# Two stacked gated recurrences over chunked sequences with projections and residual

A Trainium2 kernel in raw Bass, and a series of changes to it. Each change is traced through the code, then its result is given.

The sequence is cut into chunks of 16 steps, and `iterations` runs layer 0 on chunk `c` while layer 1 runs on chunk `c - 2`. In each step the tensor engine multiplies the small states `h0`, `rh` and `h1` by streamed weights into PSUM banks, one 32-partition quadrant per `g`; the vector engine turns the banks into SBUF and does the gate arithmetic, and the scalar engine computes the sigmoids and tanhs. Whole-chunk products for the input projection, the output of layer 0 and the input of layer 1 are spread over the steps by `Y_PRODUCTS`, `P0_PRODUCTS` and `P1_PRODUCTS` and turned at fixed steps. The GPSIMD engine adds the chunk biases, forms the residuals and writes `result`, while the sync engine moves chunks to and from DRAM. Ordering between engines, and between dependent vector instructions, comes from counting semaphores compared with step numbers, chunk numbers or, in the set-up, fixed counts.

## The inputs

The reference program's inputs, by name, type and shape:

~~~text
x: float32 [2, 2048, 512]
cond_1024: float32 [2, 512]
L0_cond_Wxz: float32 [512, 512]
L0_cond_bxz: float32 [512]
L0_cond_Whz: float32 [512, 512]
L0_cond_bhz: float32 [512]
L0_cond_Wxr: float32 [512, 512]
L0_cond_bxr: float32 [512]
L0_cond_Whr: float32 [512, 512]
L0_cond_bhr: float32 [512]
L0_cond_Wxh: float32 [512, 512]
L0_cond_bxh: float32 [512]
L0_cond_Whh: float32 [512, 512]
L0_cond_bhh: float32 [512]
L0_cond_Whq: float32 [512, 512]
L0_cond_bhq: float32 [512]
L1_cond_w_W: float32 [1024, 1024]
L1_cond_w_b: float32 [1024]
L1_cond_wx_W: float32 [512, 512]
L1_cond_wx_b: float32 [512]
L1_cond_wh_W: float32 [512, 512]
L1_cond_wh_b: float32 [512]
~~~

## The kernel

This version passes the check below.

~~~python
import numpy as np
from contextlib import ExitStack
import concourse.bass as bass
from concourse import mybir
P = 128
Q = 32
G = P // Q
def gated_recurrences(nc: bass.Bass, x_t, h_init, w_x0, w_rz, w_h, w_y, w_x1, w_fow, bias, out_t):
    fp32 = mybir.dt.float32
    ALU = mybir.AluOpType
    ACT = mybir.ActivationFunctionType
    CHUNKS, _, J, TS, B = x_t.shape
    JB = J * B
    assert TS * B == Q and J * Q == P and CHUNKS >= 5
    Y_PRODUCTS = {0: 6, 1: 5, 2: 5}
    P0_PRODUCTS = {3: 3, 4: 3, 5: 3, 6: 3, 7: 2, 8: 2}
    P1_PRODUCTS = {9: 3, 10: 3, 11: 3, 12: 3, 13: 2, 14: 2}
    assert all(sum(n.values()) == J * G for n in (Y_PRODUCTS, P0_PRODUCTS, P1_PRODUCTS))
    Y_TURN, P0_TURN, P1_TURN = 3, 9, 15
    X1_STEP = 4
    ctx = ExitStack()
    with ctx:
        def sb(name, shape):
            return ctx.enter_context(nc.sbuf_tensor(name, shape, fp32))
        def ps(name):
            return ctx.enter_context(nc.psum_tensor(name, [P, 512], fp32))
        def sem(name):
            return ctx.enter_context(nc.semaphore(name))
        wx0 = sb("wx0", [P, J, G, 3 * P])
        wrz = sb("wrz", [P, J, G, 2 * P])
        wh = sb("wh", [P, J, G, P])
        wy = sb("wy", [P, J, G, P])
        wx1 = sb("wx1", [P, J, G, 3 * P])
        wfow = sb("wfow", [P, J, G, 3 * P])
        biases = sb("biases", [P, 11, J])
        gate_bias0 = sb("gate_bias0", [P, 3, J])
        chunk_bias0 = sb("chunk_bias0", [P, 3 * J, Q])
        chunk_bias1 = sb("chunk_bias1", [P, 3 * J, Q])
        chunk_bias_y = sb("chunk_bias_y", [P, J, Q])
        hidden_bias = sb("hidden_bias", [P, J, B])
        h_first = sb("h_first", [P, J, B])
        x_in = sb("x_in", [P, J, Q])
        x_res = sb("x_res", [P, J, Q])
        h0_seq = sb("h0_seq", [P, J, Q])
        h0_last = sb("h0_last", [P, J, Q])
        y_t = sb("y_t", [P, J, Q])
        y_res = sb("y_res", [P, J, Q])
        x1 = sb("x1", [P, J, Q])
        x1_here = sb("x1_here", [P, J, Q])
        result = sb("result", [P, J, Q])
        next0 = sb("next0", [P, 3 * J, Q])
        next1 = sb("next1", [P, 3 * J, Q])
        proj0 = sb("proj0", [P, 3 * J, Q])
        proj1 = sb("proj1", [P, 3 * J, Q])
        h0 = sb("h0", [P, J, B])
        rz_t = sb("rz_t", [P, 2 * J, Q])
        h_t = sb("h_t", [P, J, Q])
        r_pre = sb("r_pre", [P, J, B])
        z_pre = sb("z_pre", [P, J, B])
        h_pre = sb("h_pre", [P, J, B])
        r = sb("r", [P, J, B])
        z = sb("z", [P, J, B])
        z_not = sb("z_not", [P, J, B])
        rh = sb("rh", [P, J, B])
        cand0 = sb("cand0", [P, J, B])
        kept0 = sb("kept0", [P, J, B])
        new0 = sb("new0", [P, J, B])
        h1 = sb("h1", [P, J, B])
        fow_t = sb("fow_t", [P, 3 * J, Q])
        fo_pre = sb("fo_pre", [P, 2 * J, B])
        fo = sb("fo", [P, 2 * J, B])
        o_not = sb("o_not", [P, J, B])
        hid = sb("hid", [P, J, B])
        gated = sb("gated", [P, J, B])
        mem = sb("mem", [P, J, B])
        cand1 = sb("cand1", [P, J, B])
        kept1 = sb("kept1", [P, J, B])
        new1 = sb("new1", [P, J, B])
        bank_rz, bank_h, bank_fow = ps("bank_rz"), ps("bank_h"), ps("bank_fow")
        bank_y, bank_p0, bank_p1 = ps("bank_y"), ps("bank_p0"), ps("bank_p1")
        consts_in = sem("consts_in")
        banks_cleared, biases_made = sem("banks_cleared"), sem("biases_made")
        x_in_loaded, x_res_loaded = sem("x_in_loaded"), sem("x_res_loaded")
        result_free = sem("result_free")
        y_mm, y_turned, y_res_done, x1_ready = sem("y_mm"), sem("y_turned"), sem("y_res_done"), sem("x1_ready")
        p0_mm, p0_turned, proj0_ready = sem("p0_mm"), sem("p0_turned"), sem("proj0_ready")
        p1_mm, p1_turned, proj1_ready = sem("p1_mm"), sem("p1_turned"), sem("proj1_ready")
        h0_last_ready, x1_here_ready = sem("h0_last_ready"), sem("x1_here_ready")
        rz_mm, h_mm = sem("rz_mm"), sem("h_mm")
        r_turned, r_summed, r_done = sem("r_turned"), sem("r_summed"), sem("r_done")
        z_turned, z_summed, z_done = sem("z_turned"), sem("z_summed"), sem("z_done")
        rh_done = sem("rh_done")
        h_turned, h_summed, cand0_done = sem("h_turned"), sem("h_summed"), sem("cand0_done")
        new0_done, h0_done, h0_kept = sem("new0_done"), sem("h0_done"), sem("h0_kept")
        fow_mm, fo_turned, w_turned = sem("fow_mm"), sem("fo_turned"), sem("w_turned")
        fo_summed, fo_done = sem("fo_summed"), sem("fo_done")
        hid_done, gated_done, mem_done = sem("hid_done"), sem("gated_done"), sem("mem_done")
        cand1_done, kept1_done, new1_done = sem("cand1_done"), sem("kept1_done"), sem("new1_done")
        h1_done, result_done = sem("h1_done"), sem("result_done")
        WEIGHTS = [(wx0, w_x0), (wrz, w_rz), (wh, w_h), (wy, w_y), (wx1, w_x1), (wfow, w_fow)]
        weights_in = [sem(f"{n}_in") for n in ("wx0", "wrz", "wh", "wy", "wx1", "wfow")]
        block = ctx.enter_context(nc.Block())
        def iterations(eng, body):
            body(0, True, False, False, True)
            body(1, True, False, True, True)
            with eng.Fori(2, CHUNKS) as c:
                body(c, True, True, True, True)
            body(CHUNKS, False, True, True, False)
            body(CHUNKS + 1, False, True, False, False)
        def turned(t, first, count):
            return t[:, first:first + count, 0:B]
        def columns(t, u, first=0, count=J):
            return t[:, first:first + count, u * B:(u + 1) * B]
        @block.sync
        def _(eng):
            def chunk_of(t, c):
                return t[bass.ds(c, 1)].rearrange("a p j t b -> p (a j) (t b)")
            eng.dma_start(x_in[:], chunk_of(x_t, 0)).then_inc(x_in_loaded, 16)
            eng.dma_start(biases[:], bias).then_inc(consts_in, 16)
            eng.dma_start(h_first[:], h_init).then_inc(consts_in, 16)
            eng.sem_inc(result_free, 16)
            for (to, of), there in zip(WEIGHTS, weights_in):
                eng.dma_start(to[:], of).then_inc(there, 16)
            eng.dma_start(x_res[:], chunk_of(x_t, 0)).then_inc(x_res_loaded, 16)
            def load_in(c, of):
                eng.wait_ge(p0_mm, c)
                eng.dma_start(x_in[:], chunk_of(x_t, of)).then_inc(x_in_loaded, 16)
            def load_res(c):
                eng.wait_ge(x1_ready, c)
                eng.dma_start(x_res[:], chunk_of(x_t, c)).then_inc(x_res_loaded, 16)
            def store(c):
                eng.wait_ge(result_done, (c + 1) * TS + 1)
                eng.dma_start(chunk_of(out_t, c), result[:]).then_inc(result_free, 16)
            load_in(1, 1)
            load_in(2, 2)
            load_res(1)
            load_in(3, 3)
            with eng.Fori(2, CHUNKS - 2) as c:
                load_res(c)
                load_in(c + 2, c + 2)
                store(c - 2)
            load_res(CHUNKS - 2)
            load_in(CHUNKS, CHUNKS - 1)
            store(CHUNKS - 4)
            load_res(CHUNKS - 1)
            for c in range(CHUNKS - 3, CHUNKS):
                store(c)
            eng.wait_ge(result_free, 16 * CHUNKS + 16)
            eng.wait_ge(x_in_loaded, 16 * CHUNKS + 16)
        @block.tensor
        def _(eng):
            BLOCKS = [(k, g) for k in range(J) for g in range(G)]
            def product(w, state, bank, blocks):
                rows, n = state.shape[2], w.shape[3]
                for k, g in blocks:
                    last = nc.tensor.matmul(bank[Q * g:Q * g + rows, 0:n], state[:, k, :], w[:, k, g, :],
                                            start=(k == 0), stop=(k == J - 1), skip_group_check=True)
                return last
            def part(counts, u):
                first = sum(n for v, n in counts.items() if v < u)
                n = counts.get(u, 0)
                return BLOCKS[first:first + n], n and first == 0, n and first + n == len(BLOCKS)
            def chunk_products(c, u, behind, ahead):
                blocks, begins, ends = part(Y_PRODUCTS, u)
                if behind and blocks:
                    if begins:
                        eng.wait_ge(h0_last_ready, c)
                    last = product(wy, h0_last, bank_y, blocks)
                    if ends:
                        last.then_inc(y_mm, 1)
                blocks, begins, ends = part(P0_PRODUCTS, u)
                if ahead and blocks:
                    if begins:
                        eng.wait_ge(x_in_loaded, (c + 2) * 16)
                    last = product(wx0, x_in, bank_p0, blocks)
                    if ends:
                        last.then_inc(p0_mm, 1)
                blocks, begins, ends = part(P1_PRODUCTS, u)
                if behind and blocks:
                    if begins:
                        eng.wait_ge(x1_ready, c)
                    last = product(wx1, x1, bank_p1, blocks)
                    if ends:
                        last.then_inc(p1_mm, 1)
            def iteration(c, layer0, layer1, behind, ahead):
                for u in range(TS):
                    if layer0:
                        eng.wait_ge(h0_done, c * TS + (u + 1))
                        product(wrz, h0, bank_rz, BLOCKS).then_inc(rz_mm, 1)
                    chunk_products(c, u, behind, ahead)
                    if layer1:
                        eng.wait_ge(h1_done, (c - 2) * TS + (u + 1))
                        product(wfow, h1, bank_fow, BLOCKS[:J * G // 2])
                    if layer0:
                        eng.wait_ge(rh_done, c * TS + (u + 1))
                        product(wh, rh, bank_h, BLOCKS).then_inc(h_mm, 1)
                    if layer1:
                        product(wfow, h1, bank_fow, BLOCKS[J * G // 2:]).then_inc(fow_mm, 1)
            eng.wait_ge(weights_in[0], 16)
            eng.wait_ge(x_in_loaded, 16)
            product(wx0, x_in, bank_p0, BLOCKS).then_inc(p0_mm, 1)
            eng.wait_ge(banks_cleared, 3)
            for there in weights_in[1:]:
                eng.wait_ge(there, 16)
            iterations(eng, iteration)
        @block.scalar
        def _(eng):
            def iteration(c, layer0, layer1, behind, ahead):
                for u in range(TS):
                    if layer0:
                        step = c * TS + (u + 1)
                        eng.wait_ge(r_summed, step)
                        nc.scalar.activation(r[:], r_pre[:], ACT.Sigmoid).then_inc(r_done, 1)
                        eng.wait_ge(z_summed, step)
                        nc.scalar.activation(z[:], z_pre[:], ACT.Sigmoid)
                        nc.scalar.activation(z_not[:], z_pre[:], ACT.Sigmoid, scale=-1.0).then_inc(z_done, 1)
                        eng.wait_ge(h_summed, step)
                        nc.scalar.activation(cand0[:], h_pre[:], ACT.Tanh).then_inc(cand0_done, 1)
                        eng.wait_ge(h0_done, step + 1)
                        nc.scalar.activation(columns(h0_seq, u), h0[:], ACT.Copy).then_inc(h0_kept, 1)
                        if u == TS - 1:
                            eng.wait_ge(h0_kept, step + 1)
                            nc.scalar.activation(h0_last[:], h0_seq[:], ACT.Copy).then_inc(h0_last_ready, 1)
                    if layer1:
                        step = (c - 2) * TS + (u + 1)
                        eng.wait_ge(fo_summed, step)
                        nc.scalar.activation(fo[:], fo_pre[:], ACT.Sigmoid).then_inc(fo_done, 1)
                        nc.scalar.activation(o_not[:], fo_pre[:, J:2 * J, :], ACT.Sigmoid, scale=-1.0)
                        eng.wait_ge(mem_done, step)
                        nc.scalar.activation(cand1[:], mem[:], ACT.Tanh).then_inc(cand1_done, 1)
            eng.sem_inc(h0_kept, 1)
            iterations(eng, iteration)
        @block.vector
        def _(eng):
            def flat(t):
                return t.rearrange("p j c -> p (j c)")
            def turn(to, bank, first, count):
                return nc.vector.transpose(flat(to[:, first:first + count, :]), bank[:, first * Q:(first + count) * Q])
            def set_up():
                for bank in (bank_rz, bank_h, bank_fow):
                    nc.vector.memset(bank[:], 0.0).then_inc(banks_cleared, 1)
                eng.wait_ge(consts_in, 32)
                nc.vector.tensor_copy(h0[:], h_first[:]).then_inc(h0_done, 1)
                nc.vector.tensor_copy(h1[:], h_first[:]).then_inc(h1_done, 1)
                nc.vector.tensor_tensor(gate_bias0[:], biases[:, 0:3, :], biases[:, 3:6, :], ALU.add).then_inc(biases_made, 1)
                for to, of in ((chunk_bias_y, biases[:, 6, :]), (hidden_bias, biases[:, 10, :]),
                               (chunk_bias1, biases[:, 7:10, :].rearrange("p m j -> p (m j)"))):
                    nc.vector.tensor_copy(to[:], of.unsqueeze(2).to_broadcast(list(to.shape))).then_inc(biases_made, 1)
                eng.wait_ge(biases_made, 4)
                of = gate_bias0[:].rearrange("p m j -> p (m j)")
                nc.vector.tensor_copy(chunk_bias0[:], of.unsqueeze(2).to_broadcast([P, 3 * J, Q])).then_inc(biases_made, 1)
            def chunk_turns(c, u, behind, ahead):
                if behind and u == Y_TURN:
                    eng.wait_ge(y_mm, c)
                    turn(y_t, bank_y, 0, J).then_inc(y_turned, 1)
                if ahead and u == P0_TURN:
                    eng.wait_ge(p0_mm, c + 2)
                    turn(next0, bank_p0, 0, 3 * J).then_inc(p0_turned, 1)
                if behind and u == P1_TURN:
                    eng.wait_ge(p1_mm, c)
                    turn(next1, bank_p1, 0, 3 * J).then_inc(p1_turned, 1)
            def iteration(c, layer0, layer1, behind, ahead):
                for u in range(TS):
                    if layer0:
                        step = c * TS + (u + 1)
                        eng.wait_ge(rz_mm, step)
                        turn(rz_t, bank_rz, 0, J).then_inc(r_turned, 1)
                        eng.wait_ge(r_turned, step)
                        if u == 0:
                            eng.wait_ge(proj0_ready, c + 1)
                        nc.vector.tensor_tensor(r_pre[:], turned(rz_t, 0, J), columns(proj0, u), ALU.add).then_inc(r_summed, 1)
                        turn(rz_t, bank_rz, J, J).then_inc(z_turned, 1)
                        eng.wait_ge(r_done, step)
                        nc.vector.tensor_tensor(rh[:], r[:], h0[:], ALU.mult).then_inc(rh_done, 1)
                        eng.wait_ge(z_turned, step)
                        nc.vector.tensor_tensor(z_pre[:], turned(rz_t, J, J), columns(proj0, u, J), ALU.add).then_inc(z_summed, 1)
                        eng.wait_ge(z_done, step)
                        eng.wait_ge(h0_kept, step)
                        nc.vector.tensor_tensor(kept0[:], z[:], h0[:], ALU.mult)
                    chunk_turns(c, u, behind, ahead)
                    if layer0:
                        eng.wait_ge(h_mm, step)
                        turn(h_t, bank_h, 0, J).then_inc(h_turned, 1)
                        eng.wait_ge(h_turned, step)
                        nc.vector.tensor_tensor(h_pre[:], turned(h_t, 0, J), columns(proj0, u, 2 * J), ALU.add).then_inc(h_summed, 1)
                        eng.wait_ge(cand0_done, step)
                        nc.vector.tensor_tensor(new0[:], z_not[:], cand0[:], ALU.mult).then_inc(new0_done, 1)
                        eng.wait_ge(new0_done, step)
                        nc.vector.tensor_tensor(h0[:], new0[:], kept0[:], ALU.add).then_inc(h0_done, 1)
                    if layer1:
                        step = (c - 2) * TS + (u + 1)
                        eng.wait_ge(fow_mm, step)
                        turn(fow_t, bank_fow, 0, 2 * J).then_inc(fo_turned, 1)
                        eng.wait_ge(fo_turned, step)
                        if u == 0:
                            eng.wait_ge(proj1_ready, c - 1)
                        nc.vector.tensor_tensor(fo_pre[:], turned(fow_t, 0, 2 * J), columns(proj1, u, 0, 2 * J), ALU.add).then_inc(fo_summed, 1)
                        turn(fow_t, bank_fow, 2 * J, J).then_inc(w_turned, 1)
                        eng.wait_ge(w_turned, step)
                        nc.vector.tensor_tensor(hid[:], turned(fow_t, 2 * J, J), hidden_bias[:], ALU.add).then_inc(hid_done, 1)
                        eng.wait_ge(hid_done, step)
                        eng.wait_ge(fo_done, step)
                        nc.vector.tensor_tensor(gated[:], fo[:, 0:J, :], hid[:], ALU.mult).then_inc(gated_done, 1)
                        eng.wait_ge(gated_done, step)
                        nc.vector.tensor_tensor(mem[:], gated[:], columns(proj1, u, 2 * J), ALU.add).then_inc(mem_done, 1)
                        eng.wait_ge(result_done, step)
                        nc.vector.tensor_tensor(kept1[:], fo[:, J:2 * J, :], h1[:], ALU.mult).then_inc(kept1_done, 1)
                        eng.wait_ge(cand1_done, step)
                        nc.vector.tensor_tensor(new1[:], o_not[:], cand1[:], ALU.mult).then_inc(new1_done, 1)
                        eng.wait_ge(new1_done, step)
                        eng.wait_ge(kept1_done, step)
                        nc.vector.tensor_tensor(h1[:], new1[:], kept1[:], ALU.add).then_inc(h1_done, 1)
            set_up()
            eng.wait_ge(p0_mm, 1)
            turn(next0, bank_p0, 0, 3 * J).then_inc(p0_turned, 1)
            iterations(eng, iteration)
        @block.gpsimd
        def _(eng):
            def fill_proj0(c):
                eng.wait_ge(p0_turned, c + 1)
                nc.gpsimd.tensor_tensor(proj0[:], next0[:], chunk_bias0[:], ALU.add).then_inc(proj0_ready, 1)
            def iteration(c, layer0, layer1, behind, ahead):
                for u in range(TS):
                    if layer0 and u == TS - 1:
                        eng.wait_ge(h_summed, (c + 1) * TS)
                        fill_proj0(c + 1)
                    if behind and u == X1_STEP:
                        eng.wait_ge(x_res_loaded, c * 16)
                        nc.gpsimd.tensor_tensor(y_res[:], x_res[:], chunk_bias_y[:], ALU.add).then_inc(y_res_done, 1)
                        eng.wait_ge(y_res_done, c)
                        eng.wait_ge(y_turned, c)
                        nc.gpsimd.tensor_tensor(x1[:], y_res[:], y_t[:], ALU.add).then_inc(x1_ready, 1)
                    if layer1:
                        if u == 0:
                            eng.wait_ge(result_free, (c - 1) * 16)
                            eng.wait_ge(x1_here_ready, c - 1)
                        eng.wait_ge(h1_done, (c - 2) * TS + (u + 2))
                        nc.gpsimd.tensor_tensor(columns(result, u), columns(x1_here, u), h1[:], ALU.add).then_inc(result_done, 1)
                if behind:
                    eng.wait_ge(p1_turned, c)
                    nc.gpsimd.tensor_tensor(proj1[:], next1[:], chunk_bias1[:], ALU.add).then_inc(proj1_ready, 1)
                    if layer1:
                        eng.wait_ge(result_done, (c - 1) * TS + 1)
                    nc.gpsimd.tensor_tensor(x1_here[:], y_res[:], y_t[:], ALU.add).then_inc(x1_here_ready, 1)
            eng.sem_inc(result_done, 1)
            eng.wait_ge(biases_made, 5)
            fill_proj0(0)
            iterations(eng, iteration)
TS = 16
def kernel(x, cond_1024, L0_cond_Wxz, L0_cond_bxz, L0_cond_Whz, L0_cond_bhz, L0_cond_Wxr, L0_cond_bxr,
           L0_cond_Whr, L0_cond_bhr, L0_cond_Wxh, L0_cond_bxh, L0_cond_Whh, L0_cond_bhh, L0_cond_Whq,
           L0_cond_bhq, L1_cond_w_W, L1_cond_w_b, L1_cond_wx_W, L1_cond_wx_b, L1_cond_wh_W, L1_cond_wh_b):
    import concourse.bacc as bacc
    from concourse.bass_utils import run_bass_kernel_spmd
    x = np.asarray(x)
    Bt, T, C = x.shape
    J = C // P
    def features(a, axis):
        a = np.moveaxis(np.asarray(a), axis, 0)
        rest = a.shape[1:]
        a = a.reshape(G, J, Q, *rest).swapaxes(1, 2).reshape(P, J, *rest)
        return a
    def streamed(*mats):
        rows = [features(m, 0).reshape(P, J, G, P) for m in mats]
        return np.ascontiguousarray(np.concatenate(rows, axis=3))
    w_W, w_b = np.asarray(L1_cond_w_W), np.asarray(L1_cond_w_b)
    t = [np.asarray(m).T for m in (L0_cond_Whr, L0_cond_Whz, L0_cond_Whh, L0_cond_Wxr, L0_cond_Wxz, L0_cond_Wxh, L0_cond_Whq)]
    bias = [L0_cond_bxr, L0_cond_bxz, L0_cond_bxh, L0_cond_bhr, L0_cond_bhz, L0_cond_bhh, L0_cond_bhq,
            w_b[:C], w_b[C:], L1_cond_wx_b, L1_cond_wh_b]
    arrays = {
        "x_t": np.ascontiguousarray(features(x, 2).reshape(P, J, Bt, T // TS, TS).transpose(3, 0, 1, 4, 2)),
        "h_init": np.ascontiguousarray(features(cond_1024, 1)),
        "w_x0": streamed(t[3], t[4], t[5]),
        "w_rz": streamed(t[0], t[1]),
        "w_h": streamed(t[2]),
        "w_y": streamed(t[6]),
        "w_x1": streamed(w_W[:C, :C], w_W[:C, C:], np.asarray(L1_cond_wx_W)),
        "w_fow": streamed(w_W[C:, :C], w_W[C:, C:], np.asarray(L1_cond_wh_W)),
        "bias": np.ascontiguousarray(np.stack([features(b, 0) for b in bias], axis=1)),
    }
    nc = bacc.Bacc("TRN2", target_bir_lowering=False, num_devices=1)
    args = [nc.dram_tensor(n, a.shape, mybir.dt.from_np(a.dtype), kind="ExternalInput").ap() for n, a in arrays.items()]
    out = nc.dram_tensor("out_t", arrays["x_t"].shape, mybir.dt.float32, kind="ExternalOutput").ap()
    gated_recurrences(nc, *args, out)
    r = run_bass_kernel_spmd(nc, [arrays], core_ids=[0])
    got = r.results[0]["out_t"]
    got = got.transpose(4, 0, 3, 1, 2).reshape(Bt, T, G, Q, J)
    return np.ascontiguousarray(got.transpose(0, 1, 2, 4, 3).reshape(Bt, T, C))
~~~

## The check

Each version is built for the chip and then run in the instruction-level simulator with its race detector on. The run must end, and the outputs must be finite and agree with the reference within bounds. A version can fail by a data race (a PSUM bank conflict among them), a semaphore race, a deadlock, NaN or inf, wrong values, a read of memory that it has not written, or a refusal by the build. The simulator fills memory that was never written with NaN and refuses most reads of bytes that still belong to an earlier tile.

## Change 1, to the kernel above

~~~diff
--- before.py
+++ after.py
@@ -12,9 +12,10 @@
     CHUNKS, _, J, TS, B = x_t.shape
     JB = J * B
     assert TS * B == Q and J * Q == P and CHUNKS >= 5
-    Y_PRODUCTS = {0: 6, 1: 5, 2: 5}
-    P0_PRODUCTS = {3: 3, 4: 3, 5: 3, 6: 3, 7: 2, 8: 2}
-    P1_PRODUCTS = {9: 3, 10: 3, 11: 3, 12: 3, 13: 2, 14: 2}
+    Y_PRODUCTS = {0: 6, 1: 6, 2: 4}
+    P0_PRODUCTS = {2: 1, 3: 3, 4: 2, 5: 3, 6: 2, 7: 3, 8: 2}
+    P1_PRODUCTS = {9: 3, 10: 2, 11: 2, 12: 3, 13: 2, 14: 2, 15: 2}
+    FOW_FIRST = 6
     assert all(sum(n.values()) == J * G for n in (Y_PRODUCTS, P0_PRODUCTS, P1_PRODUCTS))
     Y_TURN, P0_TURN, P1_TURN = 3, 9, 15
     X1_STEP = 4
@@ -183,6 +184,8 @@
                     if ends:
                         last.then_inc(p1_mm, 1)
             def iteration(c, layer0, layer1, behind, ahead):
+                for there in weights_in[1:3] if not behind else weights_in[3:] if not layer1 else ():
+                    eng.wait_ge(there, 16)
                 for u in range(TS):
                     if layer0:
                         eng.wait_ge(h0_done, c * TS + (u + 1))
@@ -190,18 +193,16 @@
                     chunk_products(c, u, behind, ahead)
                     if layer1:
                         eng.wait_ge(h1_done, (c - 2) * TS + (u + 1))
-                        product(wfow, h1, bank_fow, BLOCKS[:J * G // 2])
+                        product(wfow, h1, bank_fow, BLOCKS[:FOW_FIRST])
                     if layer0:
                         eng.wait_ge(rh_done, c * TS + (u + 1))
                         product(wh, rh, bank_h, BLOCKS).then_inc(h_mm, 1)
                     if layer1:
-                        product(wfow, h1, bank_fow, BLOCKS[J * G // 2:]).then_inc(fow_mm, 1)
+                        product(wfow, h1, bank_fow, BLOCKS[FOW_FIRST:]).then_inc(fow_mm, 1)
             eng.wait_ge(weights_in[0], 16)
             eng.wait_ge(x_in_loaded, 16)
             product(wx0, x_in, bank_p0, BLOCKS).then_inc(p0_mm, 1)
             eng.wait_ge(banks_cleared, 3)
-            for there in weights_in[1:]:
-                eng.wait_ge(there, 16)
             iterations(eng, iteration)
         @block.scalar
         def _(eng):
@@ -236,6 +237,9 @@
                 return t.rearrange("p j c -> p (j c)")
             def turn(to, bank, first, count):
                 return nc.vector.transpose(flat(to[:, first:first + count, :]), bank[:, first * Q:(first + count) * Q])
+            def new_share(to, gate, candidate):
+                return nc.vector.scalar_tensor_tensor(out=to[:], in0=gate[:], scalar=1.0, in1=candidate[:],
+                                                      op0=ALU.subtract, op1=ALU.mult)
             def set_up():
                 for bank in (bank_rz, bank_h, bank_fow):
                     nc.vector.memset(bank[:], 0.0).then_inc(banks_cleared, 1)
~~~

The change re-spreads the chunk products over the steps, splits the `wfow` product at `FOW_FIRST`, moves the later weight waits into `iteration`, and defines an uncalled `new_share`. Two things are to be checked: whether `p1_mm` can reach `c` at step 15 before the vector engine's `P1_TURN` wait needs it, and whether each of `wrz`, `wh`, `wy`, `wx1` and `wfow` is waited for before its first matmul.

The seven entries of `P1_PRODUCTS` sum to 16, so `ends` is true at step 15, where the last of the two matmuls increments `p1_mm`. Before them the tensor engine waits for `h0_done` at `c * TS + 16`: 1 from `set_up` plus steps up to 14. It then issues the `wrz` product. The vector engine meets `eng.wait_ge(p1_mm, c)` after its `rz_mm` part and ahead of its `h_mm` wait. Between `rz_mm` and `p1_mm` the tensor engine waits on nothing, so count `c` arrives. With `layer0` false, these matmuls precede that step's `h1_done` wait.

`body(0, ...)` has `behind` false and waits on `weights_in[1:3]`, `wrz` and `wh`; `wx0` was waited for in the prologue. `body(1, ...)` waits on `weights_in[3:]` ahead of `wy` at step 0 and `wx1` at step 9, and `wfow` is first read in iteration 2. Each wait asks the full 16.

The step-2 write of `bank_p0` follows `h0_done` at `c * TS + 3`, hence `proj0_ready` and `p0_turned` at `c + 1`. The `wfow` slices hold 6 and 10 blocks.

Verdict: it passes the check.

Result: the version passed the check.

## Change 2, on top of change 1

~~~diff
--- before.py
+++ after.py
@@ -68,8 +68,10 @@
         new0 = sb("new0", [P, J, B])
         h1 = sb("h1", [P, J, B])
         fow_t = sb("fow_t", [P, 3 * J, Q])
-        fo_pre = sb("fo_pre", [P, 2 * J, B])
-        fo = sb("fo", [P, 2 * J, B])
+        f_pre = sb("f_pre", [P, J, B])
+        o_pre = sb("o_pre", [P, J, B])
+        f = sb("f", [P, J, B])
+        o = sb("o", [P, J, B])
         o_not = sb("o_not", [P, J, B])
         hid = sb("hid", [P, J, B])
         gated = sb("gated", [P, J, B])
@@ -93,8 +95,10 @@
         rh_done = sem("rh_done")
         h_turned, h_summed, cand0_done = sem("h_turned"), sem("h_summed"), sem("cand0_done")
         new0_done, h0_done, h0_kept = sem("new0_done"), sem("h0_done"), sem("h0_kept")
-        fow_mm, fo_turned, w_turned = sem("fow_mm"), sem("fo_turned"), sem("w_turned")
-        fo_summed, fo_done = sem("fo_summed"), sem("fo_done")
+        fow_mm = sem("fow_mm")
+        f_turned, f_summed, f_done = sem("f_turned"), sem("f_summed"), sem("f_done")
+        o_turned, o_summed, o_done = sem("o_turned"), sem("o_summed"), sem("o_done")
+        w_turned = sem("w_turned")
         hid_done, gated_done, mem_done = sem("hid_done"), sem("gated_done"), sem("mem_done")
         cand1_done, kept1_done, new1_done = sem("cand1_done"), sem("kept1_done"), sem("new1_done")
         h1_done, result_done = sem("h1_done"), sem("result_done")
@@ -224,9 +228,11 @@
                             nc.scalar.activation(h0_last[:], h0_seq[:], ACT.Copy).then_inc(h0_last_ready, 1)
                     if layer1:
                         step = (c - 2) * TS + (u + 1)
-                        eng.wait_ge(fo_summed, step)
-                        nc.scalar.activation(fo[:], fo_pre[:], ACT.Sigmoid).then_inc(fo_done, 1)
-                        nc.scalar.activation(o_not[:], fo_pre[:, J:2 * J, :], ACT.Sigmoid, scale=-1.0)
+                        eng.wait_ge(f_summed, step)
+                        nc.scalar.activation(f[:], f_pre[:], ACT.Sigmoid).then_inc(f_done, 1)
+                        eng.wait_ge(o_summed, step)
+                        nc.scalar.activation(o[:], o_pre[:], ACT.Sigmoid).then_inc(o_done, 1)
+                        nc.scalar.activation(o_not[:], o_pre[:], ACT.Sigmoid, scale=-1.0)
                         eng.wait_ge(mem_done, step)
                         nc.scalar.activation(cand1[:], mem[:], ACT.Tanh).then_inc(cand1_done, 1)
             eng.sem_inc(h0_kept, 1)
@@ -237,9 +243,6 @@
                 return t.rearrange("p j c -> p (j c)")
             def turn(to, bank, first, count):
                 return nc.vector.transpose(flat(to[:, first:first + count, :]), bank[:, first * Q:(first + count) * Q])
-            def new_share(to, gate, candidate):
-                return nc.vector.scalar_tensor_tensor(out=to[:], in0=gate[:], scalar=1.0, in1=candidate[:],
-                                                      op0=ALU.subtract, op1=ALU.mult)
             def set_up():
                 for bank in (bank_rz, bank_h, bank_fow):
                     nc.vector.memset(bank[:], 0.0).then_inc(banks_cleared, 1)
@@ -294,21 +297,25 @@
                     if layer1:
                         step = (c - 2) * TS + (u + 1)
                         eng.wait_ge(fow_mm, step)
-                        turn(fow_t, bank_fow, 0, 2 * J).then_inc(fo_turned, 1)
-                        eng.wait_ge(fo_turned, step)
+                        turn(fow_t, bank_fow, 0, J).then_inc(f_turned, 1)
+                        eng.wait_ge(f_turned, step)
                         if u == 0:
                             eng.wait_ge(proj1_ready, c - 1)
-                        nc.vector.tensor_tensor(fo_pre[:], turned(fow_t, 0, 2 * J), columns(proj1, u, 0, 2 * J), ALU.add).then_inc(fo_summed, 1)
+                        nc.vector.tensor_tensor(f_pre[:], turned(fow_t, 0, J), columns(proj1, u), ALU.add).then_inc(f_summed, 1)
                         turn(fow_t, bank_fow, 2 * J, J).then_inc(w_turned, 1)
+                        turn(fow_t, bank_fow, J, J).then_inc(o_turned, 1)
                         eng.wait_ge(w_turned, step)
                         nc.vector.tensor_tensor(hid[:], turned(fow_t, 2 * J, J), hidden_bias[:], ALU.add).then_inc(hid_done, 1)
+                        eng.wait_ge(o_turned, step)
+                        nc.vector.tensor_tensor(o_pre[:], turned(fow_t, J, J), columns(proj1, u, J), ALU.add).then_inc(o_summed, 1)
                         eng.wait_ge(hid_done, step)
-                        eng.wait_ge(fo_done, step)
-                        nc.vector.tensor_tensor(gated[:], fo[:, 0:J, :], hid[:], ALU.mult).then_inc(gated_done, 1)
+                        eng.wait_ge(f_done, step)
+                        nc.vector.tensor_tensor(gated[:], f[:], hid[:], ALU.mult).then_inc(gated_done, 1)
                         eng.wait_ge(gated_done, step)
                         nc.vector.tensor_tensor(mem[:], gated[:], columns(proj1, u, 2 * J), ALU.add).then_inc(mem_done, 1)
+                        eng.wait_ge(o_done, step)
                         eng.wait_ge(result_done, step)
-                        nc.vector.tensor_tensor(kept1[:], fo[:, J:2 * J, :], h1[:], ALU.mult).then_inc(kept1_done, 1)
+                        nc.vector.tensor_tensor(kept1[:], o[:], h1[:], ALU.mult).then_inc(kept1_done, 1)
                         eng.wait_ge(cand1_done, step)
                         nc.vector.tensor_tensor(new1[:], o_not[:], cand1[:], ALU.mult).then_inc(new1_done, 1)
                         eng.wait_ge(new1_done, step)
~~~

The change splits the joint `fo_pre` and `fo` path into separate `f` and `o` buffers, semaphores, turns, sums and sigmoids, and drops the uncalled `new_share`. Two things are to be checked: whether the waits on `f_summed`, `o_summed`, `f_done` and `o_done` can all be met in the two engines' program orders, and whether `o_not` is complete before `new1` reads it and `o_pre` is rewritten.

In a layer-1 step the vector engine increments `f_summed` after writing `f_pre`, issues the `w` and `o` turns, writes `hid`, and increments `o_summed` after writing `o_pre`. Its waits on `f_done` and `o_done` come later, ahead of `gated` and `kept1`. The scalar engine waits for `f_summed`, increments `f_done`, waits for `o_summed`, increments `o_done`, and then needs `mem_done`. Both sums are thus signalled before the vector engine blocks on either sigmoid, and each semaphore counts one per step against `step`. The scalar engine's last layer-0 wait on another engine, `h0_done`, is met ahead of the vector engine's layer-1 part. No circle exists.

`o_not` carries no increment, but the next scalar instruction is the tanh that increments `cand1_done`. The scalar queue is strict FIFO (the Trainium skill, "PSUM — Partial Sum Buffer"). `eng.wait_ge(cand1_done, step)` stands before `new1`, so `o_not` is complete there, and its read of `o_pre` is over before the following step rewrites that buffer. A new `o_not` needs the following `o_summed`, which comes after the wait on `new1_done`.

Verdict: it passes the check.

Result: the version passed the check.

## Change 3, on top of change 2

~~~diff
--- before.py
+++ after.py
@@ -61,7 +61,6 @@
         h_pre = sb("h_pre", [P, J, B])
         r = sb("r", [P, J, B])
         z = sb("z", [P, J, B])
-        z_not = sb("z_not", [P, J, B])
         rh = sb("rh", [P, J, B])
         cand0 = sb("cand0", [P, J, B])
         kept0 = sb("kept0", [P, J, B])
@@ -72,7 +71,6 @@
         o_pre = sb("o_pre", [P, J, B])
         f = sb("f", [P, J, B])
         o = sb("o", [P, J, B])
-        o_not = sb("o_not", [P, J, B])
         hid = sb("hid", [P, J, B])
         gated = sb("gated", [P, J, B])
         mem = sb("mem", [P, J, B])
@@ -197,12 +195,12 @@
                     chunk_products(c, u, behind, ahead)
                     if layer1:
                         eng.wait_ge(h1_done, (c - 2) * TS + (u + 1))
-                        product(wfow, h1, bank_fow, BLOCKS[:FOW_FIRST])
+                        product(wfow, h1, bank_fow, BLOCKS[:J * G // 2])
                     if layer0:
                         eng.wait_ge(rh_done, c * TS + (u + 1))
                         product(wh, rh, bank_h, BLOCKS).then_inc(h_mm, 1)
                     if layer1:
-                        product(wfow, h1, bank_fow, BLOCKS[FOW_FIRST:]).then_inc(fow_mm, 1)
+                        product(wfow, h1, bank_fow, BLOCKS[J * G // 2:]).then_inc(fow_mm, 1)
             eng.wait_ge(weights_in[0], 16)
             eng.wait_ge(x_in_loaded, 16)
             product(wx0, x_in, bank_p0, BLOCKS).then_inc(p0_mm, 1)
@@ -217,8 +215,7 @@
                         eng.wait_ge(r_summed, step)
                         nc.scalar.activation(r[:], r_pre[:], ACT.Sigmoid).then_inc(r_done, 1)
                         eng.wait_ge(z_summed, step)
-                        nc.scalar.activation(z[:], z_pre[:], ACT.Sigmoid)
-                        nc.scalar.activation(z_not[:], z_pre[:], ACT.Sigmoid, scale=-1.0).then_inc(z_done, 1)
+                        nc.scalar.activation(z[:], z_pre[:], ACT.Sigmoid).then_inc(z_done, 1)
                         eng.wait_ge(h_summed, step)
                         nc.scalar.activation(cand0[:], h_pre[:], ACT.Tanh).then_inc(cand0_done, 1)
                         eng.wait_ge(h0_done, step + 1)
@@ -232,7 +229,6 @@
                         nc.scalar.activation(f[:], f_pre[:], ACT.Sigmoid).then_inc(f_done, 1)
                         eng.wait_ge(o_summed, step)
                         nc.scalar.activation(o[:], o_pre[:], ACT.Sigmoid).then_inc(o_done, 1)
-                        nc.scalar.activation(o_not[:], o_pre[:], ACT.Sigmoid, scale=-1.0)
                         eng.wait_ge(mem_done, step)
                         nc.scalar.activation(cand1[:], mem[:], ACT.Tanh).then_inc(cand1_done, 1)
             eng.sem_inc(h0_kept, 1)
@@ -243,6 +239,9 @@
                 return t.rearrange("p j c -> p (j c)")
             def turn(to, bank, first, count):
                 return nc.vector.transpose(flat(to[:, first:first + count, :]), bank[:, first * Q:(first + count) * Q])
+            def new_share(to, gate, candidate):
+                return nc.vector.scalar_tensor_tensor(out=to[:], in0=gate[:], scalar=1.0, in1=candidate[:],
+                                                      op0=ALU.subtract, op1=ALU.mult)
             def set_up():
                 for bank in (bank_rz, bank_h, bank_fow):
                     nc.vector.memset(bank[:], 0.0).then_inc(banks_cleared, 1)
@@ -291,18 +290,18 @@
                         eng.wait_ge(h_turned, step)
                         nc.vector.tensor_tensor(h_pre[:], turned(h_t, 0, J), columns(proj0, u, 2 * J), ALU.add).then_inc(h_summed, 1)
                         eng.wait_ge(cand0_done, step)
-                        nc.vector.tensor_tensor(new0[:], z_not[:], cand0[:], ALU.mult).then_inc(new0_done, 1)
+                        new_share(new0, z, cand0).then_inc(new0_done, 1)
                         eng.wait_ge(new0_done, step)
-                        nc.vector.tensor_tensor(h0[:], new0[:], kept0[:], ALU.add).then_inc(h0_done, 1)
+                        nc.vector.tensor_tensor(h0[:], kept0[:], new0[:], ALU.subtract).then_inc(h0_done, 1)
                     if layer1:
                         step = (c - 2) * TS + (u + 1)
                         eng.wait_ge(fow_mm, step)
                         turn(fow_t, bank_fow, 0, J).then_inc(f_turned, 1)
+                        turn(fow_t, bank_fow, 2 * J, J).then_inc(w_turned, 1)
                         eng.wait_ge(f_turned, step)
                         if u == 0:
                             eng.wait_ge(proj1_ready, c - 1)
                         nc.vector.tensor_tensor(f_pre[:], turned(fow_t, 0, J), columns(proj1, u), ALU.add).then_inc(f_summed, 1)
-                        turn(fow_t, bank_fow, 2 * J, J).then_inc(w_turned, 1)
                         turn(fow_t, bank_fow, J, J).then_inc(o_turned, 1)
                         eng.wait_ge(w_turned, step)
                         nc.vector.tensor_tensor(hid[:], turned(fow_t, 2 * J, J), hidden_bias[:], ALU.add).then_inc(hid_done, 1)
@@ -317,10 +316,10 @@
                         eng.wait_ge(result_done, step)
                         nc.vector.tensor_tensor(kept1[:], o[:], h1[:], ALU.mult).then_inc(kept1_done, 1)
                         eng.wait_ge(cand1_done, step)
-                        nc.vector.tensor_tensor(new1[:], o_not[:], cand1[:], ALU.mult).then_inc(new1_done, 1)
+                        new_share(new1, o, cand1).then_inc(new1_done, 1)
                         eng.wait_ge(new1_done, step)
                         eng.wait_ge(kept1_done, step)
-                        nc.vector.tensor_tensor(h1[:], new1[:], kept1[:], ALU.add).then_inc(h1_done, 1)
+                        nc.vector.tensor_tensor(h1[:], kept1[:], new1[:], ALU.subtract).then_inc(h1_done, 1)
             set_up()
             eng.wait_ge(p0_mm, 1)
             turn(next0, bank_p0, 0, 3 * J).then_inc(p0_turned, 1)
~~~

The change replaces `z_not` and `o_not` by `new_share` with a subtracting state update, turns the `w` columns earlier, and splits the `wfow` product at `J * G // 2`. Two things are to be checked: whether `kept0` minus `new0` and `kept1` minus `new1` equal the former sums, and whether the two `wfow` slices cover every entry of `BLOCKS` exactly once.

`new_share` computes `(gate - 1.0) * candidate`. The version it starts from had `z_not` as the sigmoid of minus `z_pre`, which equals 1 - z, so `new0` is now the negative of the former product. `kept0` minus `new0` is therefore z·h + (1 - z)·cand0, the former sum; `o`, `cand1` and `h1` obey the same identity. `z_done` sits on the sigmoid that writes `z`, and `kept0` waits for it; `new0` reads `z` later in the same program. The next sigmoid into `z` needs the next `z_summed`, issued after the wait on `new0_done`. For `o`, `o_done` precedes `kept1`, and `new1_done` and `kept1_done` are waited for before `h1`.

`J * G // 2` is 8 of 16 blocks. The first slice holds k = 0 and 1, the second k = 2 and 3, each with all four `g`, so every block occurs once. `start` falls at k = 0, `stop` at k = 3, and the last matmul increments `fow_mm`. The earlier `w` turn follows `fow_mm` and writes its own third of `fow_t`; `hid` still waits for `w_turned`.

Verdict: it passes the check.

Result: the version passed the check.

## Change 4, on top of change 2

~~~diff
--- before.py
+++ after.py
@@ -61,7 +61,6 @@
         h_pre = sb("h_pre", [P, J, B])
         r = sb("r", [P, J, B])
         z = sb("z", [P, J, B])
-        z_not = sb("z_not", [P, J, B])
         rh = sb("rh", [P, J, B])
         cand0 = sb("cand0", [P, J, B])
         kept0 = sb("kept0", [P, J, B])
@@ -72,7 +71,6 @@
         o_pre = sb("o_pre", [P, J, B])
         f = sb("f", [P, J, B])
         o = sb("o", [P, J, B])
-        o_not = sb("o_not", [P, J, B])
         hid = sb("hid", [P, J, B])
         gated = sb("gated", [P, J, B])
         mem = sb("mem", [P, J, B])
@@ -217,8 +215,7 @@
                         eng.wait_ge(r_summed, step)
                         nc.scalar.activation(r[:], r_pre[:], ACT.Sigmoid).then_inc(r_done, 1)
                         eng.wait_ge(z_summed, step)
-                        nc.scalar.activation(z[:], z_pre[:], ACT.Sigmoid)
-                        nc.scalar.activation(z_not[:], z_pre[:], ACT.Sigmoid, scale=-1.0).then_inc(z_done, 1)
+                        nc.scalar.activation(z[:], z_pre[:], ACT.Sigmoid).then_inc(z_done, 1)
                         eng.wait_ge(h_summed, step)
                         nc.scalar.activation(cand0[:], h_pre[:], ACT.Tanh).then_inc(cand0_done, 1)
                         eng.wait_ge(h0_done, step + 1)
@@ -232,7 +229,6 @@
                         nc.scalar.activation(f[:], f_pre[:], ACT.Sigmoid).then_inc(f_done, 1)
                         eng.wait_ge(o_summed, step)
                         nc.scalar.activation(o[:], o_pre[:], ACT.Sigmoid).then_inc(o_done, 1)
-                        nc.scalar.activation(o_not[:], o_pre[:], ACT.Sigmoid, scale=-1.0)
                         eng.wait_ge(mem_done, step)
                         nc.scalar.activation(cand1[:], mem[:], ACT.Tanh).then_inc(cand1_done, 1)
             eng.sem_inc(h0_kept, 1)
@@ -243,6 +239,9 @@
                 return t.rearrange("p j c -> p (j c)")
             def turn(to, bank, first, count):
                 return nc.vector.transpose(flat(to[:, first:first + count, :]), bank[:, first * Q:(first + count) * Q])
+            def new_share(to, gate, candidate):
+                return nc.vector.scalar_tensor_tensor(out=to[:], in0=gate[:], scalar=1.0, in1=candidate[:],
+                                                      op0=ALU.subtract, op1=ALU.mult)
             def set_up():
                 for bank in (bank_rz, bank_h, bank_fow):
                     nc.vector.memset(bank[:], 0.0).then_inc(banks_cleared, 1)
@@ -291,18 +290,18 @@
                         eng.wait_ge(h_turned, step)
                         nc.vector.tensor_tensor(h_pre[:], turned(h_t, 0, J), columns(proj0, u, 2 * J), ALU.add).then_inc(h_summed, 1)
                         eng.wait_ge(cand0_done, step)
-                        nc.vector.tensor_tensor(new0[:], z_not[:], cand0[:], ALU.mult).then_inc(new0_done, 1)
+                        new_share(new0, z, cand0).then_inc(new0_done, 1)
                         eng.wait_ge(new0_done, step)
-                        nc.vector.tensor_tensor(h0[:], new0[:], kept0[:], ALU.add).then_inc(h0_done, 1)
+                        nc.vector.tensor_tensor(h0[:], kept0[:], new0[:], ALU.subtract).then_inc(h0_done, 1)
                     if layer1:
                         step = (c - 2) * TS + (u + 1)
                         eng.wait_ge(fow_mm, step)
                         turn(fow_t, bank_fow, 0, J).then_inc(f_turned, 1)
+                        turn(fow_t, bank_fow, 2 * J, J).then_inc(w_turned, 1)
                         eng.wait_ge(f_turned, step)
                         if u == 0:
                             eng.wait_ge(proj1_ready, c - 1)
                         nc.vector.tensor_tensor(f_pre[:], turned(fow_t, 0, J), columns(proj1, u), ALU.add).then_inc(f_summed, 1)
-                        turn(fow_t, bank_fow, 2 * J, J).then_inc(w_turned, 1)
                         turn(fow_t, bank_fow, J, J).then_inc(o_turned, 1)
                         eng.wait_ge(w_turned, step)
                         nc.vector.tensor_tensor(hid[:], turned(fow_t, 2 * J, J), hidden_bias[:], ALU.add).then_inc(hid_done, 1)
@@ -317,10 +316,10 @@
                         eng.wait_ge(result_done, step)
                         nc.vector.tensor_tensor(kept1[:], o[:], h1[:], ALU.mult).then_inc(kept1_done, 1)
                         eng.wait_ge(cand1_done, step)
-                        nc.vector.tensor_tensor(new1[:], o_not[:], cand1[:], ALU.mult).then_inc(new1_done, 1)
+                        new_share(new1, o, cand1).then_inc(new1_done, 1)
                         eng.wait_ge(new1_done, step)
                         eng.wait_ge(kept1_done, step)
-                        nc.vector.tensor_tensor(h1[:], new1[:], kept1[:], ALU.add).then_inc(h1_done, 1)
+                        nc.vector.tensor_tensor(h1[:], kept1[:], new1[:], ALU.subtract).then_inc(h1_done, 1)
             set_up()
             eng.wait_ge(p0_mm, 1)
             turn(next0, bank_p0, 0, 3 * J).then_inc(p0_turned, 1)
~~~

The change removes `z_not` and `o_not`, computes `new0` and `new1` with `new_share`, subtracts them from `kept0` and `kept1`, and turns the `w` columns earlier. Two things are to be checked: whether `z_done` and `o_done` order every read of `z` and `o` after its sigmoid, and whether the operand order in `new_share` and the two subtractions gives the former state updates.

The scalar engine's sigmoid into `z` now carries `then_inc(z_done, 1)`. The vector engine passes `eng.wait_ge(z_done, step)` before `kept0`, and `new_share(new0, z, cand0)` stands further down the same program, so both reads follow the write. `eng.wait_ge(o_done, step)` stands before `kept1`, and `new_share(new1, o, cand1)` comes after it. In the other direction, the scalar engine rewrites `z` only after the next `z_summed`, which the vector engine issues after waiting for `new0_done`; it rewrites `o` only after the next `o_summed`, which follows the waits on `new1_done` and `kept1_done`.

In `new_share`, `in0` is the gate, `op0` subtracts 1.0 from it, and `op1` multiplies by the candidate, giving -(1 - z)·cand0. `h0` takes `kept0` first and `new0` second with `ALU.subtract`, so the result is z·h + (1 - z)·cand0. The `h1` line has the same order with `kept1` and `new1`. A sigmoid of the negated sum is 1 minus the sigmoid, so these are the former updates. The moved `w` turn writes columns `2 * J` onward of `fow_t`, and `hid` waits for `w_turned`.

Verdict: it passes the check.

Result: the version passed the check.

## Change 5, on top of change 2

~~~diff
--- before.py
+++ after.py
@@ -72,7 +72,6 @@
         o_pre = sb("o_pre", [P, J, B])
         f = sb("f", [P, J, B])
         o = sb("o", [P, J, B])
-        o_not = sb("o_not", [P, J, B])
         hid = sb("hid", [P, J, B])
         gated = sb("gated", [P, J, B])
         mem = sb("mem", [P, J, B])
@@ -217,8 +216,7 @@
                         eng.wait_ge(r_summed, step)
                         nc.scalar.activation(r[:], r_pre[:], ACT.Sigmoid).then_inc(r_done, 1)
                         eng.wait_ge(z_summed, step)
-                        nc.scalar.activation(z[:], z_pre[:], ACT.Sigmoid)
-                        nc.scalar.activation(z_not[:], z_pre[:], ACT.Sigmoid, scale=-1.0).then_inc(z_done, 1)
+                        nc.scalar.activation(z[:], z_pre[:], ACT.Sigmoid).then_inc(z_done, 1)
                         eng.wait_ge(h_summed, step)
                         nc.scalar.activation(cand0[:], h_pre[:], ACT.Tanh).then_inc(cand0_done, 1)
                         eng.wait_ge(h0_done, step + 1)
@@ -232,7 +230,6 @@
                         nc.scalar.activation(f[:], f_pre[:], ACT.Sigmoid).then_inc(f_done, 1)
                         eng.wait_ge(o_summed, step)
                         nc.scalar.activation(o[:], o_pre[:], ACT.Sigmoid).then_inc(o_done, 1)
-                        nc.scalar.activation(o_not[:], o_pre[:], ACT.Sigmoid, scale=-1.0)
                         eng.wait_ge(mem_done, step)
                         nc.scalar.activation(cand1[:], mem[:], ACT.Tanh).then_inc(cand1_done, 1)
             eng.sem_inc(h0_kept, 1)
@@ -243,6 +240,9 @@
                 return t.rearrange("p j c -> p (j c)")
             def turn(to, bank, first, count):
                 return nc.vector.transpose(flat(to[:, first:first + count, :]), bank[:, first * Q:(first + count) * Q])
+            def new_share(to, gate, candidate):
+                return nc.vector.scalar_tensor_tensor(out=to[:], in0=gate[:], scalar=1.0, in1=candidate[:],
+                                                      op0=ALU.subtract, op1=ALU.mult)
             def set_up():
                 for bank in (bank_rz, bank_h, bank_fow):
                     nc.vector.memset(bank[:], 0.0).then_inc(banks_cleared, 1)
@@ -291,18 +291,18 @@
                         eng.wait_ge(h_turned, step)
                         nc.vector.tensor_tensor(h_pre[:], turned(h_t, 0, J), columns(proj0, u, 2 * J), ALU.add).then_inc(h_summed, 1)
                         eng.wait_ge(cand0_done, step)
-                        nc.vector.tensor_tensor(new0[:], z_not[:], cand0[:], ALU.mult).then_inc(new0_done, 1)
+                        new_share(new0, z, cand0).then_inc(new0_done, 1)
                         eng.wait_ge(new0_done, step)
-                        nc.vector.tensor_tensor(h0[:], new0[:], kept0[:], ALU.add).then_inc(h0_done, 1)
+                        nc.vector.tensor_tensor(h0[:], kept0[:], new0[:], ALU.subtract).then_inc(h0_done, 1)
                     if layer1:
                         step = (c - 2) * TS + (u + 1)
                         eng.wait_ge(fow_mm, step)
                         turn(fow_t, bank_fow, 0, J).then_inc(f_turned, 1)
+                        turn(fow_t, bank_fow, 2 * J, J).then_inc(w_turned, 1)
                         eng.wait_ge(f_turned, step)
                         if u == 0:
                             eng.wait_ge(proj1_ready, c - 1)
                         nc.vector.tensor_tensor(f_pre[:], turned(fow_t, 0, J), columns(proj1, u), ALU.add).then_inc(f_summed, 1)
-                        turn(fow_t, bank_fow, 2 * J, J).then_inc(w_turned, 1)
                         turn(fow_t, bank_fow, J, J).then_inc(o_turned, 1)
                         eng.wait_ge(w_turned, step)
                         nc.vector.tensor_tensor(hid[:], turned(fow_t, 2 * J, J), hidden_bias[:], ALU.add).then_inc(hid_done, 1)
@@ -317,10 +317,10 @@
                         eng.wait_ge(result_done, step)
                         nc.vector.tensor_tensor(kept1[:], o[:], h1[:], ALU.mult).then_inc(kept1_done, 1)
                         eng.wait_ge(cand1_done, step)
-                        nc.vector.tensor_tensor(new1[:], o_not[:], cand1[:], ALU.mult).then_inc(new1_done, 1)
+                        new_share(new1, o, cand1).then_inc(new1_done, 1)
                         eng.wait_ge(new1_done, step)
                         eng.wait_ge(kept1_done, step)
-                        nc.vector.tensor_tensor(h1[:], new1[:], kept1[:], ALU.add).then_inc(h1_done, 1)
+                        nc.vector.tensor_tensor(h1[:], kept1[:], new1[:], ALU.subtract).then_inc(h1_done, 1)
             set_up()
             eng.wait_ge(p0_mm, 1)
             turn(next0, bank_p0, 0, 3 * J).then_inc(p0_turned, 1)
~~~

The change computes `new0` and `new1` with `new_share` and subtracts them, drops both complement sigmoids and the `o_not` buffer, keeps the `z_not` allocation, and turns the `w` columns earlier. Two things are to be checked: whether the signs in `new_share` and the subtractions reproduce the former `h0` and `h1`, and whether no remaining instruction reads `z_not` or `o_not`.

With op0 `ALU.subtract`, scalar 1.0 and op1 `ALU.mult`, `new_share` yields z·cand0 - cand0 for layer 0 and o·cand1 - cand1 for layer 1. The version it starts from multiplied the candidate by a sigmoid of the negated sum, that is by 1 - z or 1 - o, so `new0` and `new1` now hold the negated products. The state lines compute `kept0` minus `new0` and `kept1` minus `new1`; two minus signs cancel, and `h0` and `h1` keep their values.

`z_not` had one writer, the scaled sigmoid, and one reader, the `new0` line; both are gone, and its allocation of 8 fp32 per partition is touched by no instruction. `o_not` had one writer and one reader, the `new1` line; these and the buffer are gone. The reads now fall on `z` and `o`. `z_done` moved to the sigmoid that writes `z` and is waited for before `kept0`; `o_done` is waited for before `kept1`; each `new_share` follows in the same program. The waits on `new0_done` and `new1_done` end those reads before the sums that let the scalar engine overwrite the gates.

Verdict: it passes the check.

Result: the version passed the check.

## Change 6, on top of change 2

~~~diff
--- before.py
+++ after.py
@@ -197,7 +197,7 @@
                     chunk_products(c, u, behind, ahead)
                     if layer1:
                         eng.wait_ge(h1_done, (c - 2) * TS + (u + 1))
-                        product(wfow, h1, bank_fow, BLOCKS[:FOW_FIRST])
+                        product(wfow, h1, bank_fow, BLOCKS[:J * G // 2])
                     if layer0:
                         eng.wait_ge(rh_done, c * TS + (u + 1))
                         product(wh, rh, bank_h, BLOCKS).then_inc(h_mm, 1)
~~~

The change ends the first `wfow` product of a step at `J * G // 2` and leaves the second beginning at `FOW_FIRST`. Two things are to be checked: whether the two slices of `BLOCKS` together accumulate each block into `bank_fow` exactly once, and whether `fow_mm` is incremented only after the last matmul into `bank_fow`.

`BLOCKS` runs over `k` outside and `g` inside, so block (k, g) has index 4k + g and there are 16. `BLOCKS[:J * G // 2]` holds indices 0 to 7. `BLOCKS[FOW_FIRST:]`, with `FOW_FIRST = 6`, holds indices 6 to 15. Indices 6 and 7, the blocks (1, 2) and (1, 3), lie in both slices, making 18 `wfow` matmuls in a step. For them `start=(k == 0)` is false, and a matmul without the clearing flag adds where the written bit is set (the Trainium skill, "PSUM — Partial Sum Buffer"). Rows 64 to 65 and 96 to 97 of `bank_fow` therefore receive `h1[:, 1, :]` times its weights twice.

`fow_mm` is incremented by the last matmul of the second slice, block (3, 3). Matmuls complete in program order, so the vector engine reads a finished bank; the signal is sound and the contents are not.

The f, o and w sums for partitions 64 to 127, features 256 to 511, carry one of four partial products twice at every step. The wrong `h1` feeds the following step's product for all features and is added into `result`, so the output is wrong.

Verdict: it gives wrong values.

Result: the version gave wrong values.

~~~text
output 0 (2, 2048, 512): relative error 2.249e-02 (under 2e-2 is asked for); farthest at (0, 0, 441): -4.7286529541015625 for -7.431894302368164
~~~

## Change 7, on top of change 2

~~~diff
--- before.py
+++ after.py
@@ -202,7 +202,7 @@
                         eng.wait_ge(rh_done, c * TS + (u + 1))
                         product(wh, rh, bank_h, BLOCKS).then_inc(h_mm, 1)
                     if layer1:
-                        product(wfow, h1, bank_fow, BLOCKS[FOW_FIRST:]).then_inc(fow_mm, 1)
+                        product(wfow, h1, bank_fow, BLOCKS[J * G // 2:]).then_inc(fow_mm, 1)
             eng.wait_ge(weights_in[0], 16)
             eng.wait_ge(x_in_loaded, 16)
             product(wx0, x_in, bank_p0, BLOCKS).then_inc(p0_mm, 1)
~~~

The change begins the second `wfow` product of a step at `J * G // 2` and leaves the first ending at `FOW_FIRST`. Two things are to be checked: whether `fow_mm` still signals a `bank_fow` whose matmuls have all completed, and whether the two slices of `BLOCKS` together hold every block exactly once.

`product` returns its last matmul, and `fow_mm` is attached to that of `BLOCKS[J * G // 2:]`, block (3, 3). Matmuls complete in program order, so when the count rises every `wfow` matmul issued in the step has landed. The four k = 0 blocks lie at indices 0 to 3 of the first slice, so each quadrant is started afresh. The signal is properly placed.

Block (k, g) has index 4k + g in `BLOCKS`, 16 in all. `BLOCKS[:FOW_FIRST]` holds indices 0 to 5, and the second slice holds 8 to 15. Six and eight make 14: indices 6 and 7, the blocks (1, 2) and (1, 3), are in neither. The product of `h1[:, 1, :]` with `wfow[:, 1, 2, :]` and `wfow[:, 1, 3, :]` is never formed.

Quadrants 2 and 3 of `bank_fow` then sum three of the four `k` terms, 384 of 512 input features. The f, o and w parts of output features 256 to 511 are short at every step, `h1` carries the error into all features at the following step, and `result` adds that `h1`. The output values are wrong.

Verdict: it gives wrong values.

Result: the version gave wrong values.

~~~text
output 0 (2, 2048, 512): relative error 2.339e-02 (under 2e-2 is asked for); farthest at (0, 0, 396): 6.718730926513672 for 2.1386055946350098
~~~

## Change 8, to the kernel above

~~~diff
--- before.py
+++ after.py
@@ -200,8 +200,6 @@
             eng.wait_ge(x_in_loaded, 16)
             product(wx0, x_in, bank_p0, BLOCKS).then_inc(p0_mm, 1)
             eng.wait_ge(banks_cleared, 3)
-            for there in weights_in[1:]:
-                eng.wait_ge(there, 16)
             iterations(eng, iteration)
         @block.scalar
         def _(eng):
~~~

The change removes the loop in which the tensor engine waits on `weights_in[1:]` before it enters `iterations`. Two things are to be checked: whether the DMAs into `wrz`, `wh`, `wy`, `wx1` and `wfow` are each ordered before the first `product` that reads them, and whether `banks_cleared` still orders the memsets of `bank_rz`, `bank_h` and `bank_fow` before their first matmuls.

The sync engine issues the six weight DMAs in a row, each with its own semaphore raised by 16. Of these the tensor engine now waits only for `weights_in[0]`, which covers `wx0`. Its earliest loop instruction is `product(wrz, h0, bank_rz, BLOCKS)` at step 0 of iteration 0, behind `h0_done` at 1. The vector engine raises that after `consts_in` reaches 32, the count of the `biases` and `h_first` loads. No wait on this path concerns `wrz`, whose DMA carries 128 × 4096 fp32, 2 MiB. Completion of `wx0` on the same queue does not show `wrz` complete, since the DMA into `wrz` is issued after the one into `wx0`.

`eng.wait_ge(banks_cleared, 3)` remains ahead of `iterations`, and `set_up` increments once for each of the three memsets. That ordering holds.

`wh`, later in the same step, `wy` and `wx1` in iteration 1, and `wfow` in iteration 2 have lost their waits too. `wrz` is met first because its product opens step 0. That matmul reads `wrz` while the DMA may still be writing it, a data race.

Verdict: it fails with a data race.

Result: the version failed with a data race.

~~~text
RaceCondition: Single-core race (core 0)
READ(wrz) without proper synchronization with prior op WRITE(wrz) that updates wrz_in to 16, but this READ only waited on wrz_in >= 0. The prior op is SDMA packets on HWDGE queue of SP (qSPDynamicHW) engines 0,1,2,3,4,5,6,7,8,9,10,11,12,13,14,15 (#4 on engine 0).
Prior Instruction I-57 :  SP DMACopy out=[dt.float32@wrz_set:[[4096, 128], [1, 4096]]] in=[dt.float32@w_rz_set:[[4096, 128], [1, 4096]]] queue=qSPDynamicHW mode=Copy oob_is_err=True cce_op=AluOpType.bypass single_packet=False ant_dge_precooked=True  update:S[wrz_in]+=16
[cut]
~~~
